# A change to a kernel

A Trainium2 kernel in raw Bass. Each change is traced through the code before it is run; then its result is given, and at the end why.

## The inputs

From the reference program:

~~~python
kernel_name = 'mk_adaln_ffn_d1_seqx_r2_9873a9'
~~~

The reference program's inputs, by name, type and shape:

~~~text
x: float32 [8, 512, 2048]
itok_B_3_7: int32 [8]
L0_cond_A: float32 [8, 2048, 16]
L0_cond_B: float32 [8, 16, 2048]
L0_ffn_weight: float32 [2048, 2048]
L0_ffn_bias: float32 [2048]
L0_ffn_gate_w: float32 [8, 2048]
L0_ffn_in_channel_scale: float32 [8, 2048]
L0_ffn_out_channel_scale: float32 [8, 2048]
~~~

## The kernel

This version passes the check below. Lines that stand in the diff are not repeated here, as marked.

~~~python
from contextlib import ExitStack
import concourse.bass as bass
from concourse import mybir
P = 128
F32 = mybir.dt.float32
F16 = mybir.dt.float16
BF16 = mybir.dt.bfloat16
I32 = mybir.dt.int32
ALU = mybir.AluOpType
ACT = mybir.ActivationFunctionType
AX = mybir.AxisListType
def adaln_ffn(nc, x, ids, lora_a, lora_b, weight, bias, gate_w, ics, ocs, out):
    NB, S, H = x.shape
    NA, O, R = lora_a.shape
    E = gate_w.shape[0]
    C = H // P
    T = S // P
    QW = 512
    Q = O // QW
# ... lines 20 to 25 stand in the diff
    WT = O // P
# ... lines 27 to 32 stand in the diff
    a_v = lora_a.rearrange("a (p c) r -> a p (c r)", c=C)
    w_v = weight.rearrange("(w p) h -> w p h", p=P)
    gate_v = gate_w.rearrange("e (p c) -> p e c", c=C)
    ics_v = ics.rearrange("e (p c) -> p e c", c=C)
    with ExitStack() as ctx:
        def sb(name, shape, dt):
            return ctx.enter_context(nc.sbuf_tensor(name, shape, dt))
        def ps(name, shape, dt):
            return ctx.enter_context(nc.psum_tensor(name, shape, dt))
        def sem(name):
            return ctx.enter_context(nc.semaphore(name))
# ... lines 44 to 57 stand in the diff
        rT = sb("r_T", [K2, 2, T, P], BF16)
        work = sb("work", [P, (OSB + 2) * QW], F32)
        oscale = work[:, 0:OSB * QW].rearrange("p (n q) -> p n q", n=OSB)
        scaled = work[:, OSB * QW:(OSB + 2) * QW].rearrange("p (n q) -> p n q", n=2)
        sgn = work[:, 0:H].bitcast(F16).rearrange("p (n h) -> p n h", n=2)
        bsel = m
        acols = bc[:].rearrange("p c b w -> p (c b w)")[:, 0:C * P].rearrange("p (c n) -> p c n", c=C)
        ident = sb("ident", [P, P], F32)
        ident16 = sb("ident16", [P, P], F16)
        identb = sb("identb", [P, P], BF16)
        rw = sb("b_to_weights", [P, NB, BW], F32)
        ga = sb("gate_a", [P, E], F32)
        diag = sb("batch_diag", [P, NB], F32)
        absmax = sb("absmax", [P, NB + 1], F32)
        allmax = sb("allmax", [P, NB + 1], F32)
        pow2 = sb("pow2", [P, NB + 1], F32)
        upscale = sb("upscale", [P, NB + 1], F32)
        unscale = sb("unscale", [P, NB], F32)
        unow = sb("unscale_now", [P, 2], F32)
        idrow = sb("id_row", [1, NB], I32)
        bxl = sb("bx_logits", [P, T, BW], F32)
        mx = sb("logit_max", [P, T], F32)
        ex = sb("exps", [P, T, E], F32)
        sm = sb("exp_sum", [P, T], F32)
        rs = sb("exp_sum_inv", [P, T], F32)
        rt = sb("routing", [P, T, E], F32)
# ... lines 84 to 98 stand in the diff
               psOs[:].bitcast(F16).rearrange("p (c n) -> p c n", c=HALF)]
        ids_in = sem("ids_in")
        small_in = sem("small_in")
        bias_in = sem("bias_in")
        ocs_in = sem("ocs_in")
        a_in = sem("a_in")
        b_in = sem("b_in")
# ... lines 106 to 117 stand in the diff
        scale_ok = sem("scale_ok")
        ascaled = sem("a_scaled")
        bcmm_done = sem("bcmm_done")
        bc_ok = sem("bc_ok")
        sign_ok = sem("sign_ok")
        wtr_done = sem("wtr_done")
        wt_ok = sem("wt_ok")
        bcur_ok = sem("bcur_ok")
        gfull_ok = sem("gfull_ok")
        ghigh_ok = sem("ghigh_ok")
        glow_ok = sem("glow_ok")
# ... lines 129 to 134 stand in the diff
        exp_in = sem("exp_in")
        exp_ok = sem("exp_ok")
        rp_ok = sem("rp_ok")
        pr_done = sem("pr_done")
        pT_ok = sem("pT_ok")
        rT_ok = sem("rT_ok")
        pre_done = sem("pre_done")
        os_done = sem("os_done")
        oscale_ok = sem("oscale_ok")
        mul_done = sem("mul_done")
# ... lines 145 to 153 stand in the diff
            def at(self, per, c):
                if isinstance(self.j, int):
                    return per * (2 * self.j + self.par) + c
                return self.j * (2 * per) + (per * self.par + c)
            def half(self, per, c):
                return self.j * per + c
        def steps(eng, body):
            with eng.Fori(0, NB // 2 - 1) as j:
                body(Step(j, 0), True, True)
                body(Step(j, 1), True, True)
            body(Step(NB // 2 - 1, 0), True, False)
            body(Step(NB // 2 - 1, 1), False, False)
        @block.sync
        def _(sp):
            def load_x(b, par, q, who):
# ... lines 169 to 186 stand in the diff
            def body(k, ahead, ahead2):
                b = k.at(1, 0)
                src_out = out_v[b] if isinstance(b, int) else out_v[bass.ds(b, 1)].rearrange("b p t h -> (b p) t h")
                def reload(q):
                    b2 = k.at(1, 2)
                    src = x_v[b2] if isinstance(b2, int) else x_v[bass.ds(b2, 1)].rearrange("b p t h -> (b p) t h")
                    sp.wait_ge(stored[k.par][q], k.half(16, 16))
                    load_x(b2, k.par, q, src)
                for q in range(Q):
                    sp.wait_ge(out_ok, k.at(UN, T * (q + 1)))
                    sp.dma_start(src_out[:, :, q * QW:(q + 1) * QW],
                                 xb[:, k.par, :, q * QW:(q + 1) * QW]).then_inc(stored[k.par][q], 16)
                    if ahead2 and q >= 1:
                        reload(q - 1)
                if ahead2:
                    reload(Q - 1)
            steps(sp, body)
            for par in range(2):
                for q in range(Q):
                    sp.wait_ge(stored[par][q], 16 * (NB // 2))
        @block.gpsimd
        def _(pool):
            nc.gpsimd.memset(ident[:], 0.0).then_inc(ident_ok, 1)
            pool.wait_ge(ident_ok, 1)
            nc.gpsimd.affine_select(out=ident[:], in_=ident[:], compare_op=ALU.not_equal, fill=1.0, base=0,
                                    pattern=[[-1, P]], channel_multiplier=1).then_inc(ident_ok, 1)
# ... lines 213 to 223 stand in the diff
            nc.gpsimd.tensor_tensor(asel[:].rearrange("p b c r -> p b (c r)"),
                                    asel[:].rearrange("p b c r -> p b (c r)"),
                                    upscale[:, 0:NB].unsqueeze(2).broadcast_to([P, NB, C * R]),
                                    ALU.mult).then_inc(ascaled, 1)
            pool.wait_ge(ascaled, 2)
            def g_full(b, par, grp, gate_count):
                a = asel[:, b] if isinstance(b, int) else asel[:, bass.ds(b, 1)].rearrange("p b c r -> p (b c) r")
                a = a[:, grp * CQ:(grp + 1) * CQ, :].unsqueeze(3).broadcast_to([P, CQ, R, E])
                for c in range(CQ):
                    cc = grp * CQ + c
                    i = nc.gpsimd.tensor_tensor(gtmp[:, grp % 2, c].rearrange("p (r e) -> p r e", e=E), a[:, c],
                                                icss[:, :, cc].unsqueeze(1).broadcast_to([P, R, E]), ALU.mult)
# ... lines 236 to 246 stand in the diff
                    if 4 * b + grp == 1:
                        pool.wait_ge(bc_ok, C // 2)
                        take_weights(0, 0)
                        take_weights(1, 1)
# ... lines 251 to 257 stand in the diff
                    q, t = divmod(s, T)
                    if s == 0:
                        pool.wait_ge(xtr_done, k.at(UN, UN))
                    xs = xb[:, k.par, t, q * QW:(q + 1) * QW]
                    nc.gpsimd.tensor_tensor(xs, xs, biasb[:, q * QW:(q + 1) * QW], ALU.add).then_inc(xbias_ok, 1)
                    if ahead2 and t == 1:
                        pool.wait_ge(glow_ok, k.at(Q, 2 * Q + q - 1))
                        g_full(k.at(1, 2), k.par, q, None)
            steps(pool, body)
        @block.scalar
        def _(act):
            act.dma_start(idrow[:], ids.rearrange("(a b) -> a b", a=1)).then_inc(ids_in, 16)
            act.dma_start(gate[:], gate_v).then_inc(small_in, 16)
            act.dma_start(icss[:], ics_v).then_inc(small_in, 16)
            act.dma_start(ofull, ocs).then_inc(ocs_in, 16)
            act.wait_ge(ids_in, 16)
            for b in range(NB):
                a = act.value_load(idrow[0:1, b:b + 1], min_val=0, max_val=NA - 1)
                act.dma_start(asel[:, b].rearrange("p c r -> p (c r)"),
# ... lines 277 to 290 stand in the diff
                    act.wait_ge(pre_done, used)
                nc.scalar.activation(m[:, q * QW:(q + 1) * QW], psM[:, q % 2, :], ACT.Copy, scale=unow[:, par:par + 1]).then_inc(m_ok, 1)
            def exps(count):
                act.wait_ge(exp_in, count)
                nc.scalar.activation(ex[:], ex[:], ACT.Exp).then_inc(exp_ok, 1)
            def evac_r(par, count, used):
                act.wait_ge(pr_done, count)
                if used is not None:
                    act.wait_ge(os_done, used)
                nc.scalar.activation(rT[:, par], psR[0:K2], ACT.Copy).then_inc(rT_ok, 1)
            for w in range(WT):
                act.wait_ge(w_in[w % 4], 16 * (w // 4 + 1))
# ... lines 303 to 321 stand in the diff
                for s in range(UN):
                    q, t = divmod(s, T)
                    act.wait_ge(os_done, k.at(UN, s + 1))
                    act.wait_ge(mul_done, k.at(UN, s + 1))
# ... lines 326 to 332 stand in the diff
                            act.wait_ge(m_done, k.at(Q, Q))
                        g_high(k.par, q)
                    if ahead:
                        if s == SOFT:
                            exps(k.at(1, 2))
                        if s == PTR:
                            evac_r(1 - k.par, k.at(1, 2), k.at(UN, 1))
                        if t == 3:
                            evac_m(1 - k.par, q, k.at(Q, Q + q + 1), k.at(UN, s + 1))
            steps(act, body)
# ... lines 343 to 360 stand in the diff
            V.tensor_reduce(diag[:], ident[:].rearrange("p (b r) -> p b r", r=R), AX.X, ALU.add).then_inc(prep, 1)
# ... lines 362 to 379 stand in the diff
                dve.wait_ge(bcmm_done, c // 2 + 1)
                V.tensor_copy(bc[:, c:c + 2].rearrange("p c b w -> p c (b w)"),
                              psM[:, (c // 2) % 2, 0:2 * NB * BW].rearrange("p (c n) -> p c n", c=2)).then_inc(bc_ok, 1)
            def g_low(par, grp, count):
                dve.wait_ge(ghigh_ok, count)
# ... lines 385 to 396 stand in the diff
                                    ALU.subtract).then_inc(exp_in, 1)
                if part == 1:
                    dve.wait_ge(exp_ok, b(1, 1))
                    link(V.tensor_reduce(sm[:], ex[:], AX.X, ALU.add), 3)
                    link(V.reciprocal(rs[:], sm[:]), 4)
                    link(V.tensor_tensor(rt[:], ex[:], rs[:].unsqueeze(2).broadcast_to([P, T, E]), ALU.mult), 5)
                    V.tensor_tensor(pn[:], bxl[:, :, 0:R].unsqueeze(3).broadcast_to([P, T, R, E]),
                                    rt[:].unsqueeze(2).broadcast_to([P, T, R, E]), ALU.mult).then_inc(rp_ok, 1)
                if part == 2:
                    for i in range(PARTS):
                        src = rt if i == 0 else rd
                        for jj in range(PARTS):
                            ins = V.tensor_copy(rparts[:, :, i, jj, :], src[:])
                            if i == PARTS - 1:
                                if jj == PARTS - 1:
                                    ins.then_inc(rp_ok, 1)
                            elif jj == 0:
                                ins.then_inc(chain, 1)
                        if i < PARTS - 1:
                            dve.wait_ge(chain, b(CH, 6 + 2 * i))
                            link(V.tensor_tensor(rd[:], src[:], rparts[:, :, i, 0, :], ALU.subtract), 7 + 2 * i)
            def evac_p(par, count, used):
                dve.wait_ge(pr_done, count)
# ... lines 420 to 432 stand in the diff
            evac_p(0, 1, None)
            def body(k, ahead, ahead2):
                for s in range(UN):
                    q, t = divmod(s, T)
                    n = s % 2
                    dve.wait_ge(pre_done, k.at(UN, s + 1))
                    dve.wait_ge(oscale_ok, k.at(UN, s + 1))
                    V.tensor_tensor(scaled[:, n], psPre[:], oscale[:, s % OSB], ALU.mult).then_inc(mul_done, 1)
                    dve.wait_ge(mul_done, k.at(UN, s + 3))
                    dve.wait_ge(xbias_ok, k.at(UN, s + 1))
                    xs = xb[:, k.par, t, q * QW:(q + 1) * QW]
                    V.tensor_tensor(xs, xs, scaled[:, n], ALU.add).then_inc(out_ok, 1)
                    if ahead2 and t == 3:
# ... lines 446 to 451 stand in the diff
                            evac_p(1 - k.par, k.at(1, 2), k.at(UN, 1))
            for i in range(OSB):
                V.memset(mx[:, i:i + 1], 0.0).then_inc(mul_done, 1)
            steps(dve, body)
        @block.tensor
# ... lines 457 to 481 stand in the diff
                for c in range(t * CQ, (t + 1) * CQ):
                    for part in range(2):
                        i = mm(psM[:, q % 2, :], g[:, par, part, c, :], wt[:, c, q * QW:(q + 1) * QW],
                               start=(c == 0 and part == 0), stop=(c == C - 1 and part == 1))
                if t == T - 1:
                    i.then_inc(m_done, 1)
            def transpose_pr(ready):
                pe.wait_ge(rp_ok, ready)
                for t in range(T):
                    nc.tensor.transpose(psP[:, t, :], pn[:, t].rearrange("p r e -> p (r e)"), ident[:])
# ... lines 492 to 497 stand in the diff
                i = mm(psP[:, 0, 0:E], acols[:, c, :], gate[:, :, c], start=(c == 0), stop=(c == C - 1))
            i.then_inc(ga_done, 1)
            pe.wait_ge(b_in, 16 * NB)
            pe.wait_ge(rw_ok, 2)
            for c in range(C):
                if c >= 4 and c % 2 == 0:
                    pe.wait_ge(bc_ok, c // 2 - 1)
                i = mm(psM[:, (c // 2) % 2, (c % 2) * NB * BW:(c % 2 + 1) * NB * BW], bsel[:, c * P:(c + 1) * P],
# ... lines 506 to 534 stand in the diff
                    q, t = divmod(s, T)
                    sl = slice(q * QW, (q + 1) * QW)
                    if s == 0:
                        pe.wait_ge(pT_ok, k.at(1, 1))
                    if t == 0:
                        pe.wait_ge(m_ok, k.at(Q, q + 1))
                    pe.wait_ge(mul_done, k.at(UN, s + 2))
                    mm(psPre[:], pT[:, k.par, t, :], m[:, sl], start=True, stop=True).then_inc(pre_done, 1)
                    if s == 0:
                        pe.wait_ge(rT_ok, k.at(1, 1))
# ... lines 545 to 560 stand in the diff
            steps(pe, body)
_INS = ['x', 'itok_B_3_7', 'L0_cond_A', 'L0_cond_B', 'L0_ffn_weight', 'L0_ffn_bias', 'L0_ffn_gate_w',
        'L0_ffn_in_channel_scale', 'L0_ffn_out_channel_scale']
def kernel(**inputs):
    import numpy as _np
    import concourse.bacc as _bacc
    from concourse import mybir as _mybir
    from concourse.bass_utils import run_bass_kernel_spmd as _run
    nc = _bacc.Bacc("TRN2", target_bir_lowering=False, num_devices=1, dynamic_dma_scratch_size=1024)
    arrays, args = {}, []
    for name in _INS:
        a = _np.ascontiguousarray(inputs[name])
        arrays[f"in_{name}_dram"] = a
        args.append(nc.dram_tensor(f"in_{name}_dram", a.shape, _mybir.dt.from_np(a.dtype), kind="ExternalInput").ap())
    shape = inputs['x'].shape
    args.append(nc.dram_tensor("out_0_dram", shape, _mybir.dt.float32, kind="ExternalOutput").ap())
    adaln_ffn(nc, *args)
    r = _run(nc, [arrays], core_ids=[0])
    return r.results[0]["out_0_dram"]
~~~

## The check

Each version is built for the chip and then run in the instruction-level simulator with its race detector on. The run must end, and the outputs must be finite and agree with the reference within bounds. A version can fail by a data race, a semaphore race, a deadlock, NaN or inf, wrong values, a read of memory that it has not written, or a refusal by the build. The simulator fills memory that was never written with NaN and refuses most reads of bytes that still belong to an earlier tile.

## Change 1, to the kernel above

~~~diff
--- before.py
+++ after.py
@@ -20,6 +20,7 @@
     CQ = C // Q
     RE = R * E
     BW = R + E
+    CT = 32
     PARTS = 3
     K2 = PARTS * PARTS * E
     UN = Q * T
@@ -27,6 +28,7 @@
     HALF = C // 2
     OSB = 2
     XTB = 4
+    assert CQ * CT == P and BW <= CT and XTB == CQ
     assert RE == P and NB * R == P and H == O and Q * CQ == C and CQ == T == 4 and NB == 8
     x_v = x.rearrange("b (t p) h -> b p t h", p=P)
     out_v = out.rearrange("b (t p) h -> b p t h", p=P)
@@ -44,14 +46,14 @@
         wt = sb("sign_w_T", [P, C, O], F16)
         xb = sb("x_rows", [P, 2, T, H], F32)
         bc = sb("bx_logit_weights", [P, C, NB, BW], F32)
-        bcur = sb("bx_logit_weights_now", [P, 2, C, BW], F32)
+        bcur = sb("bx_logit_weights_now", [P, 2, C, CT], F32)
         asel = sb("a_selected", [P, NB, C, R], F32)
         icss = sb("in_scale_scaled", [P, E, C], F32)
         gate = sb("gate_cols", [P, E, C], F32)
         g = sb("g_parts", [P, 2, 2, C, RE], F16)
         gtmp = sb("g_full", [P, 2, CQ, RE], F32)
         m = sb("m_rows", [P, O], F32)
-        xT = sb("x_T", [P, XTB, CQ, P], F32)
+        xT = sb("x_T", [P, XTB, T, P], F32)
         biasb = sb("bias_rows", [P, O], F32)
         oparts = sb("out_scale_stack", [K2, O], BF16)
         pT = sb("p_T", [P, 2, T, P], F32)
@@ -84,15 +86,19 @@
         rd = sb("routing_rest", [P, T, E], F32)
         rparts = sb("routing_parts", [P, T, PARTS, PARTS, E], BF16)
         pn = sb("p_rows", [P, T, R, E], F32)
-        op16 = g[0:E].rearrange("p a b c n -> p (a b c n)")[:, 0:PARTS * O].bitcast(BF16).rearrange(
-            "p (i o) -> p i o", i=PARTS)
-        ofull = xT[0:E, :, :, :].rearrange("p n c q -> p (n c q)")
+        ofull = biasb[0:E, :]
+        op16 = [g[0:E, 1, 0].rearrange("p c n -> p (c n)").bitcast(BF16),
+                g[0:E, 1, 1].rearrange("p c n -> p (c n)").bitcast(BF16),
+                pT[0:E].rearrange("p a t n -> p (a t n)").bitcast(BF16)]
+        accs = pn[:].rearrange("p t r e -> p (t r e)")
+        fold = sb("tile_fold", [P, BW], F32)
         psM = ps("ps_m", [P, 2, QW], F32)
         psT = ps("ps_x_T", [P, 2, QW], F32)
         psPre = ps("ps_pre", [P, QW], F32)
         psOs = ps("ps_oscale", [P, QW], F32)
         psP = ps("ps_p_T", [P, T, P], F32)
         psS = ps("ps_small", [P, QW], F32)
+        psA = psP[:].rearrange("p t n -> p (t n)")
         acc = psS[:, 0:T * BW].rearrange("p (t w) -> p t w", t=T)
         psR = psS[:, QW // 2:QW].bitcast(BF16).rearrange("p (t n) -> p t n", t=T)
         psW = [psPre[:].bitcast(F16).rearrange("p (c n) -> p c n", c=HALF),
@@ -106,12 +112,15 @@
         w_in = [sem(f"w_in{i}") for i in range(4)]
         x_in = [[sem(f"x_in{i}_{q}") for q in range(Q)] for i in range(2)]
         stored = [[sem(f"stored{i}_{q}") for q in range(Q)] for i in range(2)]
+        osplit = sem("osplit")
         ostack_in = sem("ostack_in")
         ident_ok = sem("ident_ok")
         opart_ok = sem("opart_ok")
         max_ok = sem("max_ok")
         allmax_ok = sem("allmax_ok")
         acols_ok = sem("acols_ok")
+        bcur_zero = sem("bcur_zero")
+        fold_ok = sem("fold_ok")
         ga_done = sem("ga_done")
         prep = sem("prep")
         rw_ok = sem("rw_ok")
@@ -129,6 +138,8 @@
         xtr_done = sem("xtr_done")
         xT_ok = sem("xT_ok")
         bx_done = sem("bx_done")
+        acc_ok = sem("acc_ok")
+        fold_done = sem("fold_done")
         m_done = sem("m_done")
         m_ok = sem("m_ok")
         chain = sem("chain")
@@ -145,9 +156,10 @@
         xbias_ok = sem("xbias_ok")
         out_ok = sem("out_ok")
         block = ctx.enter_context(nc.Block())
-        UNITS = [[2 * s, 2 * s + 1] if s < 6 else [s + 6] if s < 10 else [] for s in range(UN)]
-        SOFT = 10
-        PTR = 13
+        UNITS = [[2 * s, 2 * s + 1] if 2 * s < C else [] for s in range(UN)]
+        FOLD = C // 2
+        SOFT = FOLD + 1
+        PTR = SOFT + 3
         class Step:
             def __init__(self, j, par):
                 self.j, self.par = j, par
@@ -169,18 +181,20 @@
                 return sp.dma_start(xb[:, par, :, q * QW:(q + 1) * QW],
                                     who[:, :, q * QW:(q + 1) * QW]).then_inc(x_in[par][q], 16)
             for w in range(WT):
+                if w == 2:
+                    sp.wait_ge(ids_in, 16)
                 if w >= 4:
                     sp.wait_ge(sign_ok, w - 3)
                 sp.dma_start(xb[:, 1, w % 4, :], w_v[w]).then_inc(w_in[w % 4], 16)
-                if w % 4 == 3:
+                if w % 4 == 0:
                     load_x(0, 0, w // 4, x_v[0])
-                if w == 3:
+                if w == 8:
                     sp.wait_ge(opart_ok, 3)
                     for i in range(PARTS):
                         for jj in range(PARTS):
                             row = (i * PARTS + jj) * E
-                            src = op16[:, jj, :]
-                            sp.dma_start(oparts[row:row + E, :], src).then_inc(ostack_in, 16)
+                            sp.dma_start(oparts[row:row + E, :], op16[jj]).then_inc(ostack_in, 16)
+                    sp.dma_start(biasb[:], bias.rearrange("(a o) -> a o", a=1).broadcast_to([P, O])).then_inc(bias_in, 16)
             sp.wait_ge(sign_ok, WT)
             for q in range(Q):
                 load_x(1, 1, q, x_v[1])
@@ -213,11 +227,18 @@
             pool.wait_ge(ident_ok, 2)
             nc.gpsimd.tensor_copy(ident16[:], ident[:]).then_inc(ident_ok, 1)
             nc.gpsimd.tensor_copy(identb[:], ident[:]).then_inc(ident_ok, 1)
-            pool.wait_ge(a_in, 16 * NB)
-            nc.gpsimd.tensor_copy(acols.rearrange("p c (b r) -> p b c r", b=NB), asel[:]).then_inc(acols_ok, 1)
+            nc.gpsimd.memset(bcur[:], 0.0).then_inc(bcur_zero, 1)
+            for jj in range(CQ):
+                sl = slice(jj * CT, jj * CT + BW)
+                if jj == 0:
+                    nc.gpsimd.tensor_copy(fold[:], ident[:, sl]).then_inc(fold_ok, 1)
+                else:
+                    pool.wait_ge(fold_ok, jj)
+                    nc.gpsimd.tensor_tensor(fold[:], fold[:], ident[:, sl], ALU.add).then_inc(fold_ok, 1)
             pool.wait_ge(max_ok, 2)
             nc.gpsimd.partition_all_reduce(allmax[:], absmax[:], P, bass.bass_isa.ReduceOp.max).then_inc(allmax_ok, 1)
             pool.wait_ge(scale_ok, 1)
+            pool.wait_ge(acols_ok, 1)
             pool.wait_ge(ga_done, 1)
             nc.gpsimd.tensor_tensor(icss[:], icss[:], upscale[:, NB:NB + 1].unsqueeze(2).broadcast_to([P, E, C]),
                                     ALU.mult).then_inc(ascaled, 1)
@@ -236,11 +257,13 @@
                 i.then_inc(gfull_ok, 1)
             def take_weights(b, par):
                 src = bc[:, :, b, :] if isinstance(b, int) else bc[:, :, bass.ds(b, 1), :].rearrange("p c b w -> p c (b w)")
-                nc.gpsimd.tensor_copy(bcur[:, par], src).then_inc(bcur_ok, 1)
+                nc.gpsimd.tensor_copy(bcur[:, par, :, 0:BW], src).then_inc(bcur_ok, 1)
                 u = unscale[:, b:b + 1] if isinstance(b, int) else unscale[:, bass.ds(b, 1)]
                 nc.gpsimd.tensor_copy(unow[:, par:par + 1], u).then_inc(bcur_ok, 1)
             for b in range(2):
                 for grp in range(Q):
+                    if b == 1 and grp == 0:
+                        pool.wait_ge(ostack_in, 16 * K2 // E)
                     if 4 * b + grp >= 2:
                         pool.wait_ge(glow_ok, 4 * b + grp - 1)
                     g_full(b, b % 2, grp, None)
@@ -251,7 +274,7 @@
             pool.wait_ge(bias_in, 16)
             def body(k, ahead, ahead2):
                 if ahead2:
-                    pool.wait_ge(bx_done, k.at(UN, UN))
+                    pool.wait_ge(bx_done, k.at(Q, Q))
                     pool.wait_ge(m_ok, k.at(Q, Q))
                     take_weights(k.at(1, 2), k.par)
                 for s in range(UN):
@@ -277,14 +300,13 @@
                               a_v[bass.ds(a, 1)].rearrange("a p n -> (a p) n")).then_inc(a_in, 16)
                 act.dma_start(bsel[b * R:(b + 1) * R, :],
                               lora_b[bass.ds(a, 1)].rearrange("a r i -> (a r) i")).then_inc(b_in, 16)
-            act.dma_start(biasb[:], bias.rearrange("(a o) -> a o", a=1).broadcast_to([P, O])).then_inc(bias_in, 16)
             def g_high(par, grp):
                 nc.scalar.activation(g[:, par, 0, grp * CQ:(grp + 1) * CQ, :], gtmp[:, grp % 2], ACT.Copy).then_inc(ghigh_ok, 1)
             def evac_x(u, count, tr, free):
                 act.wait_ge(xtr_done, tr)
                 if free is not None:
                     act.wait_ge(bx_done, free)
-                nc.scalar.activation(xT[:, u % XTB], psT[:, u % 2, :].rearrange("p (c n) -> p c n", c=CQ), ACT.Copy).then_inc(xT_ok, 1)
+                nc.scalar.activation(xT[:, u % XTB], psT[:, u % 2, :].rearrange("p (t n) -> p t n", t=T), ACT.Copy).then_inc(xT_ok, 1)
             def evac_m(par, q, count, used):
                 act.wait_ge(m_done, count)
                 if used is not None:
@@ -303,19 +325,19 @@
                 if w >= 2:
                     act.wait_ge(wtr_done, 2 * (w - 1))
                 nc.scalar.activation(sgn[:, w % 2, :], xb[:, 1, w % 4, :], ACT.Sign).then_inc(sign_ok, 1)
-                if w < 8:
-                    if w == 0:
-                        act.wait_ge(ostack_in, 16 * K2 // E)
-                    act.wait_ge(gfull_ok, w + 1)
-                    g_high(w // 4, w % 4)
-                q, t = divmod(w, 4)
-                if t == 3:
-                    for tt in range(T):
-                        u = q * T + tt
-                        evac_x(u, None, u + 1, u - XTB + 1 if u >= XTB else None)
-                    if q == 0:
+                if 3 <= w < 7 or w >= 8 and w < 12:
+                    n = w - 3 if w < 7 else w - 4
+                    act.wait_ge(gfull_ok, n + 1)
+                    g_high(n // 4, n % 4)
+                evac_x(w, None, w + 1, w // CQ if w >= XTB else None)
+                if w >= 8 and w % 4 == 0:
+                    if w == 8:
                         act.wait_ge(bcmm_done, C // 2)
+                        act.wait_ge(bcur_ok, 4)
+                    q = w // 4 - 2
                     evac_m(0, q, q + 1, None)
+            for q in range(Q - 2, Q):
+                evac_m(0, q, q + 1, None)
             exps(1)
             evac_r(0, 1, None)
             def body(k, ahead, ahead2):
@@ -326,7 +348,7 @@
                     nc.scalar.activation(oscale[:, s % OSB, :], psOs[:], ACT.Copy).then_inc(oscale_ok, 1)
                     if ahead:
                         for u in UNITS[s]:
-                            evac_x(u, None, k.at(UN, UN + u + 1), k.at(UN, UN + u - XTB + 1))
+                            evac_x(u, None, k.at(C, C + u + 1), k.at(Q, Q + u // CQ))
                     if ahead2 and t == 2:
                         act.wait_ge(gfull_ok, k.at(Q, 2 * Q + q + 1))
                         if q == 0:
@@ -343,18 +365,24 @@
         @block.vector
         def _(dve):
             V = nc.vector
-            dve.wait_ge(ocs_in, 16)
-            V.tensor_copy(op16[:, 0, :], ofull).then_inc(opart_ok, 1)
-            dve.wait_ge(opart_ok, 1)
-            V.tensor_tensor(ofull, ofull, op16[:, 0, :], ALU.subtract).then_inc(prep, 1)
-            dve.wait_ge(prep, 1)
-            V.tensor_copy(op16[:, 1, :], ofull).then_inc(opart_ok, 1)
-            dve.wait_ge(opart_ok, 2)
-            V.tensor_tensor(op16[:, 2, :], ofull, op16[:, 1, :], ALU.subtract).then_inc(opart_ok, 1)
+            def split_oscale():
+                dve.wait_ge(ocs_in, 16)
+                V.tensor_copy(op16[0], ofull).then_inc(opart_ok, 1)
+                dve.wait_ge(opart_ok, 1)
+                V.tensor_tensor(ofull, ofull, op16[0], ALU.subtract).then_inc(osplit, 1)
+                dve.wait_ge(osplit, 1)
+                V.tensor_copy(op16[1], ofull).then_inc(opart_ok, 1)
+                dve.wait_ge(opart_ok, 2)
+                V.tensor_tensor(op16[2], ofull, op16[1], ALU.subtract).then_inc(opart_ok, 1)
+            def evac_w(w):
+                for half in range(2):
+                    dve.wait_ge(wtr_done, 2 * w + half + 1)
+                    V.tensor_copy(wt[:, half * HALF:(half + 1) * HALF, w * P:(w + 1) * P], psW[half]).then_inc(wt_ok, 1)
             dve.wait_ge(small_in, 32)
             V.tensor_reduce(absmax[:, NB:NB + 1], icss[:].rearrange("p e c -> p (e c)"), AX.X, ALU.max,
                             apply_absolute_value=True).then_inc(max_ok, 1)
             dve.wait_ge(a_in, 16 * NB)
+            V.tensor_copy(acols.rearrange("p c (b r) -> p b c r", b=NB), asel[:]).then_inc(acols_ok, 1)
             V.tensor_reduce(absmax[:, 0:NB], asel[:].rearrange("p b c r -> p b (c r)"), AX.X, ALU.max,
                             apply_absolute_value=True).then_inc(max_ok, 1)
             dve.wait_ge(ident_ok, 4)
@@ -362,18 +390,20 @@
             V.tensor_copy(rw[:, :, 0:R], ident[:].rearrange("p (b r) -> p b r", r=R)).then_inc(rw_ok, 1)
             dve.wait_ge(allmax_ok, 1)
             V.tensor_scalar(allmax[:], allmax[:], 2.0 ** -100, None, ALU.max).then_inc(prep, 1)
-            dve.wait_ge(prep, 3)
+            dve.wait_ge(prep, 2)
             V.tensor_scalar(pow2[:].bitcast(I32), allmax[:].bitcast(I32), 0x7F800000, None,
                             ALU.bitwise_and).then_inc(prep, 1)
-            dve.wait_ge(prep, 4)
+            dve.wait_ge(prep, 3)
             V.reciprocal(upscale[:], pow2[:]).then_inc(prep, 1)
             V.tensor_scalar(unscale[:], pow2[:, 0:NB], pow2[:, NB:NB + 1], 2.0 ** -13, ALU.mult, ALU.mult).then_inc(prep, 1)
-            dve.wait_ge(prep, 5)
+            dve.wait_ge(prep, 4)
             V.tensor_scalar(upscale[:, 0:NB], upscale[:, 0:NB], 2.0 ** 7, None, ALU.mult).then_inc(prep, 1)
             V.tensor_scalar(upscale[:, NB:NB + 1], upscale[:, NB:NB + 1], 2.0 ** 6, None, ALU.mult).then_inc(scale_ok, 1)
+            evac_w(0)
+            evac_w(1)
             dve.wait_ge(ga_done, 1)
             V.tensor_copy(ga[:], psP[:, 0, 0:E]).then_inc(prep, 1)
-            dve.wait_ge(prep, 8)
+            dve.wait_ge(prep, 7)
             V.tensor_tensor(rw[:, :, R:BW], ga[:].unsqueeze(1).broadcast_to([P, NB, E]),
                             diag[:].unsqueeze(2).broadcast_to([P, NB, E]), ALU.mult).then_inc(rw_ok, 1)
             for c in range(0, C, 2):
@@ -385,12 +415,17 @@
                 sl = slice(grp * CQ, (grp + 1) * CQ)
                 V.tensor_tensor(g[:, par, 1, sl, :], gtmp[:, grp % 2], g[:, par, 0, sl, :], ALU.subtract).then_inc(glow_ok, 1)
             CH = 9
+            def evac_acc(b, first):
+                dve.wait_ge(bx_done, b(Q, Q))
+                if not first:
+                    dve.wait_ge(pr_done, b(1, 0))
+                V.tensor_copy(accs, psA).then_inc(acc_ok, 1)
             def softmax(b, part):
                 def link(i, c):
                     i.then_inc(chain, 1)
                     dve.wait_ge(chain, b(CH, c))
                 if part == 0:
-                    dve.wait_ge(bx_done, b(UN, UN))
+                    dve.wait_ge(fold_done, b(1, 1))
                     link(V.tensor_copy(bxl[:], acc), 1)
                     link(V.tensor_reduce(mx[:], bxl[:, :, R:BW], AX.X, ALU.max), 2)
                     V.tensor_tensor(ex[:], bxl[:, :, R:BW], mx[:].unsqueeze(2).broadcast_to([P, T, E]),
@@ -420,13 +455,15 @@
                 if used is not None:
                     dve.wait_ge(pre_done, used)
                 V.tensor_copy(pT[:, par], psP[:]).then_inc(pT_ok, 1)
-            for w in range(WT):
-                if w < 8:
-                    g_low(w // 4, w % 4, w + 1)
-                for half in range(2):
-                    dve.wait_ge(wtr_done, 2 * w + half + 1)
-                    V.tensor_copy(wt[:, half * HALF:(half + 1) * HALF, w * P:(w + 1) * P], psW[half]).then_inc(wt_ok, 1)
+            for w in range(2, WT):
+                evac_w(w)
+                if w == 5:
+                    split_oscale()
+                if 3 <= w < 7 or w >= 8 and w < 12:
+                    n = w - 3 if w < 7 else w - 4
+                    g_low(n // 4, n % 4, n + 1)
             fixed = lambda per, c: c
+            evac_acc(fixed, True)
             softmax(fixed, 0)
             softmax(fixed, 1)
             softmax(fixed, 2)
@@ -446,6 +483,8 @@
                         g_low(k.par, q, k.at(Q, 2 * Q + q + 1))
                     if ahead:
                         nxt = lambda per, c: k.at(per, per + c)
+                        if s == FOLD:
+                            evac_acc(nxt, False)
                         if SOFT <= s < SOFT + 3:
                             softmax(nxt, s - SOFT)
                         if s == PTR:
@@ -457,25 +496,27 @@
         def _(pe):
             mm = nc.tensor.matmul
             def transpose_x(u, par, loaded, free):
-                q, t = divmod(u, T)
                 if loaded is not None:
-                    pe.wait_ge(x_in[par][q], loaded)
+                    pe.wait_ge(x_in[par][u // CQ], loaded)
                 if free is not None:
                     pe.wait_ge(xT_ok, free)
-                for c in range(CQ):
-                    i = nc.tensor.transpose(psT[:, u % 2, c * P:(c + 1) * P],
-                                            xb[:, par, t, q * QW + c * P:q * QW + (c + 1) * P], ident[:])
+                for t in range(T):
+                    i = nc.tensor.transpose(psT[:, u % 2, t * P:(t + 1) * P], xb[:, par, t, u * P:(u + 1) * P],
+                                            ident[:])
                 i.then_inc(xtr_done, 1)
-            def product_x(u, par, ready, free):
-                q, t = divmod(u, T)
+            def product_x(grp, par, ready):
+                pe.wait_ge(xT_ok, ready)
+                for jj in range(CQ):
+                    i = mm(psA[jj * CT:(jj + 1) * CT, :], bcur[:, par, grp * CQ + jj, :],
+                           xT[:, jj].rearrange("p t n -> p (t n)"), start=(grp == 0), stop=(grp == Q - 1))
+                i.then_inc(bx_done, 1)
+            def fold_tiles(ready, free):
                 if free is not None:
                     pe.wait_ge(rT_ok, free)
-                pe.wait_ge(xT_ok, ready)
-                for c in range(CQ):
-                    cc = q * CQ + c
-                    i = mm(acc[:, t, :], xT[:, u % XTB, c, :], bcur[:, par, cc, :],
-                           start=(u == 0 and c == 0), stop=(cc == C - 1), skip_group_check=True)
-                i.then_inc(bx_done, 1)
+                pe.wait_ge(acc_ok, ready)
+                for t in range(T):
+                    i = mm(acc[:, t, :], accs[:, t * P:(t + 1) * P], fold[:], start=True, stop=True)
+                i.then_inc(fold_done, 1)
             def product_m(q, t, par, free):
                 if t == 0 and free is not None:
                     pe.wait_ge(m_ok, free)
@@ -492,6 +533,18 @@
                 for t in range(T):
                     i = nc.tensor.transpose(psR[0:K2, t, :], rparts[:, t].rearrange("p i j e -> p (i j e)"), identb[:])
                 i.then_inc(pr_done, 1)
+            def transpose_w(w):
+                pe.wait_ge(sign_ok, w + 1)
+                for half in range(2):
+                    if w >= 1:
+                        pe.wait_ge(wt_ok, 2 * (w - 1) + half + 1)
+                    for c in range(HALF):
+                        i = nc.tensor.transpose(psW[half][:, c, :],
+                                                sgn[:, w % 2, half * HALF + c:H:C], ident16[:])
+                    i.then_inc(wtr_done, 1)
+            pe.wait_ge(ident_ok, 4)
+            transpose_w(0)
+            transpose_w(1)
             pe.wait_ge(small_in, 32)
             pe.wait_ge(acols_ok, 1)
             for c in range(C):
@@ -506,29 +559,27 @@
                        rw[:].rearrange("p b w -> p (b w)"), start=(c % 2 == 0), stop=True, skip_group_check=True)
                 if c % 2 == 1:
                     i.then_inc(bcmm_done, 1)
+            transpose_x(0, 0, 16, None)
+            transpose_x(1, 0, None, None)
             pe.wait_ge(bc_ok, C // 2)
-            for w in range(WT):
-                pe.wait_ge(sign_ok, w + 1)
-                for half in range(2):
-                    if w >= 1:
-                        pe.wait_ge(wt_ok, 2 * (w - 1) + half + 1)
-                    for c in range(HALF):
-                        i = nc.tensor.transpose(psW[half][:, c, :],
-                                                sgn[:, w % 2, half * HALF + c:H:C], ident16[:])
-                    i.then_inc(wtr_done, 1)
-                if w % 4 == 3:
-                    q = w // 4
+            for w in range(2, WT + 4):
+                if w < WT:
+                    transpose_w(w)
+                    transpose_x(w, 0, 16 if w % CQ == 0 else None, w - 1)
+                    if w % CQ == CQ - 1:
+                        if w < CQ:
+                            pe.wait_ge(bcur_ok, 2)
+                            pe.wait_ge(fold_ok, CQ)
+                        product_x(w // CQ, 0, w + 1)
+                if w == WT:
+                    fold_tiles(1, None)
+                if w >= 4:
+                    q, t = divmod(w - 4, T)
+                    if t == 0:
+                        pe.wait_ge(wt_ok, 2 * w)
                     if q == 0:
-                        pe.wait_ge(bcur_ok, 2)
-                    for t in range(T):
-                        u = q * T + t
-                        transpose_x(u, 0, 16 if t == 0 else None, u - 1 if u >= 2 else None)
-                        product_x(u, 0, u + 1, None)
-                    pe.wait_ge(wt_ok, 2 * (w + 1))
-                    if q == 0:
-                        pe.wait_ge(glow_ok, Q)
-                    for t in range(T):
-                        product_m(q, t, 0, q - 1 if q >= 2 else None)
+                        pe.wait_ge(glow_ok, t + 1)
+                    product_m(q, t, 0, q - 1 if q >= 2 else None)
             transpose_pr(2)
             def body(k, ahead, ahead2):
                 for s in range(UN):
@@ -545,16 +596,18 @@
                     mm(psOs[:], rT[:, k.par, t, :], oparts[:, sl], start=True, stop=True).then_inc(os_done, 1)
                     if ahead:
                         for u in UNITS[s]:
-                            uq, ut = divmod(u, T)
                             transpose_x(u, 1 - k.par,
-                                        (k.half(16, 16) if k.par == 0 else k.half(16, 32)) if ut == 0 else None,
-                                        k.at(UN, UN + u - 1))
+                                        k.half(16, 16 + 16 * k.par) if u % CQ == 0 else None,
+                                        k.at(C, C + u - 1))
                         if s == 0:
                             pe.wait_ge(glow_ok, k.at(Q, 2 * Q))
                             pe.wait_ge(bcur_ok, k.at(2, 4))
                         product_m(q, t, 1 - k.par, k.at(Q, Q + q - 1))
                         for u in UNITS[s]:
-                            product_x(u, 1 - k.par, k.at(UN, UN + u + 1), k.at(1, 1) if u == 0 else None)
+                            if u % CQ == CQ - 1:
+                                product_x(u // CQ, 1 - k.par, k.at(C, C + u + 1))
+                        if s == FOLD:
+                            fold_tiles(k.at(1, 2), None)
                         if s == PTR:
                             transpose_pr(k.at(2, 4))
             pe.wait_ge(ostack_in, 16 * K2 // E)
~~~

### Trace

1. The hunks, in order.
- Constants: `CT = 32` and an assert. With C=16, Q=T=CQ=4, R=16, E=8, BW=24, NB=8, UN=WT=16, O=H=2048.
- SBUF: `bcur` widens to 32 columns and `xT` is renamed in shape.
- Aliases: `ofull` moves to `biasb[0:E]`; `op16` becomes three pieces, in `g[...,1,0]`, `g[...,1,1]` and `pT`; `accs` lies over `pn`; `fold` is new; `psA` lies over `psP`.
- Semaphores: `osplit`, `bcur_zero`, `fold_ok`, `acc_ok`, `fold_done`. `UNITS`, `FOLD=8`, `SOFT=9`, `PTR=12`.
- sync: new load order, the ostack DMAs at w == 8, and the bias load.
- gpsimd: `bcur` memset, `fold` build, `acols` copy removed, `ostack_in` gate added.
- scalar: bias DMA removed; `evac_x` now runs once in every weight iteration.
- vector: `split_oscale`, `evac_w(0)`, `evac_w(1)`, `acols` copy, `evac_acc`.
- tensor: `transpose_x` by channel tile, `product_x` into column tiles, `fold_tiles`, and `transpose_w(0)`, `transpose_w(1)` ahead of the gate product.

2. Does SBUF still hold it? Bytes per partition:
- wt 65536, xb 65536, bc 12288, bcur 4096, asel 8192, icss and gate 1024, g 16384, gtmp 4096: 177152.
- m, xT and biasb 24576, oparts 4096, pT 4096, rT 2048, work 8192: 220160.
- The identities 1024, rw 768, the small scale tensors about 280: about 222232.
- bxl 384, mx/ex/sm/rs/rt/rd 432, rparts 576, pn 2048, fold 96: about 225768.

The limit is 229376 less the scratch of 1024 and a little more, so about 228,200. About 2.4 KB is left, and padding of some 35 tensors by at most 32 bytes each stays under that.

3. Are the alias shapes right? `g[0:E, 1, 0]` is 16·128 = 2048 f16 values, which become 2048 bf16. `pT[0:E]` is 2·4·128 = 1024 f32, also 2048 bf16. `accs` is 4·16·8 = 512 f32, the width of `psA`. All match.

4. Can the split pieces be overwritten before the ostack DMAs read them? The `g` par 1 halves are written by `g_high` and `g_low` with n = 4..7, and those need `gfull_ok` 5 and up. Pool gates that on `pool.wait_ge(ostack_in, 16 * K2 // E)`, which is 144 for nine DMAs. `pT` is written by `evac_p`, later on DVE than `g_low` with n = 4, hence behind the same gate. `biasb` is reloaded only after `sp.wait_ge(opart_ok, 3)`. These are ordered.

5. Is the product mathematically the same? Quadrant jj of `psA` collects channel tiles c ≡ jj mod 4, with `start` at grp 0. The Trainium skill, on its PSUM page, makes groups in different quadrants of one bank independent. `fold[p, w]` is 1 where p = 32·jj + w. Rows 24..31 of each quadrant hold zeros from the memset and meet zero rows of `fold`. The values agree.

6. Are `bcur`'s zeros ordered with PE? No shown line waits on `bcur_zero`. PE waits `bcur_ok` 2, which a later Pool instruction raises. The Trainium skill's TensorE page calls GPSIMD strict FIFO per Q7, and an instruction completes only when all eight cores are done. Both writes split over the same partitions, so the memset is covered.

7. `psP` reuse: `ga` is read by DVE before `rw_ok` 2, which PE awaits. Within a step, grp 0 is issued at s = 1 after `pe.wait_ge(pT_ok, k.at(1, 1))`. `transpose_pr` comes after `fold_tiles`, which waits `acc_ok`. `pn` is reused behind `pr_done`. Clean.

8. Now the start of the queues, by hand. ACT, w = 0: it waits `w_in[0]` at 16, issues Sign(0) and raises `sign_ok` to 1. The `g_high` condition is false at w = 0. Then, inside the same loop body, comes `evac_x(w, None, w + 1, ...)`, whose first line is `act.wait_ge(xtr_done, tr)` with tr = 1. ACT can reach Sign(1) only past that wait.

9. Who raises `xtr_done`? Only `i.then_inc(xtr_done, 1)` in `transpose_x`, on PE. Where is the first call? PE order is `pe.wait_ge(ident_ok, 4)`, `transpose_w(0)`, `transpose_w(1)`, the gate product, the bc products, then `transpose_x(0, 0, 16, None)`.

10. Can PE get there? `transpose_w(0)` waits `sign_ok` 1, which is met. `transpose_w(1)` begins with `pe.wait_ge(sign_ok, w + 1)`, that is `sign_ok` ≥ 2. The only increment of `sign_ok` in the printed lines is the Sign activation, and the second is Sign(1) at w = 1.

11. Might ACT issue Sign(1) past its blocked wait? Sign(1) lies behind the `xtr_done` wait in ACT's own instruction stream, and ACT is strict FIFO. PE's permitted pull-ahead covers LDWEIGHTS only; its MATMULs stay in program order, so `transpose_x(0)` cannot overtake `transpose_w(1)`. The cycle is closed: ACT waits for `xtr_done` 1 from PE, while PE waits for `sign_ok` 2 from ACT.

12. Could the indentation place `evac_x` outside the loop? The line stands at the depth of `if 3 <= w < 7 or w >= 8 and w < 12:` and uses `w // CQ if w >= XTB else None`, so it belongs to every trip, including w = 0. The old code called `evac_x` only at t == 3, and PE had no such early transposes.

13. What happens elsewhere meanwhile? DVE copies w = 0 in `evac_w(0)`, then waits at `evac_w(1)` for `wtr_done` 3. Pool waits for `ga_done` from PE. SP waits at w = 4 for `sign_ok` 1, which is met, then at w = 5 for `sign_ok` 2. None of them raises `sign_ok` or `xtr_done`, so all engines stop.

14. Weighing: the cycle is independent of timing and is met in the first weight iterations, before any output. Space, the aliases and the PSUM column tiles gave no earlier fault; the remaining risk is a builder check on the interleaved column groups, for which no line shows a refusal. The forecast is a hang, with ACT at `xtr_done` ≥ 1 and PE at `sign_ok` ≥ 2.

Verdict before the run: it deadlocks (chance of passing: 3 in 100).

### Result

The version deadlocked.

~~~text
DeadlockException: Deadlock detected!
simulate(): machine quiescent with 32 timeline(s) still parked — deadlock:
  core 0 I-1512: parked on SemWait { wait: SyncWait { sync_type: semaphore, id: 143, ant_name: Some("wtr_done"), wait_mode: sem_ge_imm, wait_value: Some(3), wait_reg: None }, receive_overhead_ns: 7 }
  core 0 I-2319: parked on SemWait { wait: SyncWait { sync_type: semaphore, id: 142, ant_name: Some("sign_ok"), wait_mode: sem_ge_imm, wait_value: Some(2), wait_reg: None }, receive_overhead_ns: 12 }
  core 0 I-281: parked on SemWait { wait: SyncWait { sync_type: semaphore, id: 135, ant_name: Some("ga_done"), wait_mode: sem_ge_imm, wait_value: Some(1), wait_reg: None }, receive_overhead_ns: 35 }
[cut]
~~~

## Why change 1 failed

Another version passed the same check. Against the failing version:

~~~diff
--- before.py
+++ after.py
@@ -329,7 +329,8 @@
                     n = w - 3 if w < 7 else w - 4
                     act.wait_ge(gfull_ok, n + 1)
                     g_high(n // 4, n % 4)
-                evac_x(w, None, w + 1, w // CQ if w >= XTB else None)
+                for u in [[], [], [0, 1, 2]][w] if w < 3 else [w]:
+                    evac_x(u, None, u + 1, u // CQ if u >= XTB else None)
                 if w >= 8 and w % 4 == 0:
                     if w == 8:
                         act.wait_ge(bcmm_done, C // 2)
~~~

In its w = 0 trip ACT issues Sign(0), raising `sign_ok` to 1, then enters `evac_x(w, None, w + 1, ...)` and waits for `xtr_done` 1. Only `transpose_x` raises that, and PE reaches `transpose_x(0, 0, 16, None)` after `transpose_w(0)`, `transpose_w(1)` and the gate and bc products. `transpose_w(1)` waits for `sign_ok` 2, which Sign(1) raises, and Sign(1) lies behind ACT's blocked wait. The cycle closes.

The message fits: DVE's `evac_w(1)` wants `wtr_done` 3 (2·1+0+1), Pool waits for `ga_done` 1, and someone waits for `sign_ok` 2. That last could be PE, or SP at w = 5. ACT's wait is in the cut part, so the message alone does not name the pair; the code gives it, and the repair, which changes only when `evac_x` is called, bears it out.

The repair calls `evac_x` for no unit at w = 0 and 1, and for units 0, 1, 2 at w = 2. Sign(0) to Sign(2) then precede the first `xtr_done` wait, and at w = 2 Sign needs, besides its loaded rows, only `wtr_done` 2, from `transpose_w(0)`. PE's `transpose_x(2)` needs `xT_ok` 1, which unit 0 gives. This is a cure.

The rule is from the code: the waits and increments in the program orders of all engines together must not form a cycle. A chip would hang too (not run). In the original kernel `evac_x` first ran at w = 3, after Sign(3).

The trace in hindsight. Steps 8 to 11 decided it: ACT waits for `xtr_done` 1 while PE waits for `sign_ok` 2. Step 13's stops for DVE (`wtr_done` 3) and Pool (`ga_done`) are in the message. The byte total of step 2 recounts to 225768, under the limit of about 228,200. The passing version keeps the same buffers, aliases and column-tile products, so the space and column-group doubts are settled for build and simulator, not for a chip. ACT's parked wait was not printed, so that half rests on the code and on the repair that passed.

To carry over. When work is moved to earlier trips of a loop on one engine, place its first wait beside the producing engine's program order, and check that nothing the producer needs first lies behind that wait.
